# A change to a kernel

A Trainium2 kernel in raw Bass. Each change is traced through the code before it is run; then its result is given, and at the end why.

## The inputs

From the reference program:

~~~python
kernel_name = 'mk_prb_d1_jaxref_r4_421ae0'
_drawn_inputs = setup_inputs
def setup_inputs(seed: int=0):
    np.random.seed(seed)
    _w = jnp.asarray
    def _L0_attn_setup():
        import jax, jax.numpy as jnp
        import numpy as np
        D_MODEL = 256
        N_HEADS = 16
        HEAD_DIM = D_MODEL // N_HEADS
        BUCKET = 64
        key = jax.random.key(seed)
        k1, k2, k3 = jax.random.split(key, 3)
        B, T = (4, 1024)
        x = jax.random.normal(k1, (B, T, D_MODEL), dtype=jnp.float32)
        W_qkv = jax.random.normal(k2, (3 * D_MODEL, D_MODEL), dtype=jnp.float32) * D_MODEL ** (-0.5)
        W_out = jax.random.normal(k3, (D_MODEL, D_MODEL), dtype=jnp.float32) * D_MODEL ** (-0.5)
        return {'x': x, 'W_qkv': W_qkv, 'W_out': W_out}
    _L0_attn_in = _L0_attn_setup()
    def _L0_ffn_setup():
        import jax, jax.numpy as jnp
        import numpy as np
        BLOCK = 16
        _GRID = jnp.array([0.0, 0.5, 1.0, 1.5, 2.0, 3.0, 4.0, 6.0], dtype=jnp.float32)
        _MID = jnp.array([0.25, 0.75, 1.25, 1.75, 2.5, 3.5, 5.0], dtype=jnp.float32)
        def fp4_quant_dequant(x):
            shape = x.shape
            xb = x.reshape(shape[:-1] + (shape[-1] // BLOCK, BLOCK))
            scale = jnp.max(jnp.abs(xb), axis=-1, keepdims=True) / 6.0
            scale = jnp.maximum(scale, jnp.float32(1e-12))
            xn = xb / scale
            idx = jnp.searchsorted(_MID, jnp.abs(xn))
            q = _GRID[idx] * jnp.sign(xn) * scale
            return q.reshape(shape)
        def fp4_linear(x, w):
            xq = fp4_quant_dequant(x)
            wq = fp4_quant_dequant(w)
            return jnp.einsum('bsk,nk->bsn', xq, wq)
        key = jax.random.key(seed)
        k1, k2, k3, k4 = jax.random.split(key, 4)
        H, I = (256, 704)
        x = jax.random.normal(k1, (4, 1024, H), dtype=jnp.float32)
        w_gate = jax.random.normal(k2, (I, H), dtype=jnp.float32) * 0.02
        w_up = jax.random.normal(k3, (I, H), dtype=jnp.float32) * 0.02
        w_down = jax.random.normal(k4, (H, I), dtype=jnp.float32) * 0.02
        return {'x': x, 'w_gate': w_gate, 'w_up': w_up, 'w_down': w_down}
    _L0_ffn_in = _L0_ffn_setup()
    _d = {'L0_attn_x': _L0_attn_in['x'], 'L0_attn_W_qkv': _L0_attn_in['W_qkv'], 'L0_attn_W_out': _L0_attn_in['W_out'], 'L0_ffn_w_gate': _L0_ffn_in['w_gate'], 'L0_ffn_w_up': _L0_ffn_in['w_up'], 'L0_ffn_w_down': _L0_ffn_in['w_down']}
    _x0 = _d['L0_attn_x']
    _d['L0_attn_x'] = jax.random.normal(jax.random.fold_in(jax.random.key(seed), 1), (8, 2048, 256), dtype=_x0.dtype)
    del _x0
    return _d
def setup_inputs(seed=0):
    import zlib
    import numpy as np
    out = dict(_drawn_inputs(seed))
    spreads = {}
    factors = {}
    for name, (base, spread) in spreads.items():
        noise = np.random.default_rng([zlib.crc32(name.encode()), seed]).standard_normal(out[name].shape)
        drawn = base * np.exp(spread * noise) if base else spread * noise
        out[name] = jnp.asarray(drawn.astype(out[name].dtype))
    for name, factor in factors.items():
        out[name] = (out[name] * factor).astype(out[name].dtype)
    return out
~~~

## The kernel

This version passes the check below. Parts that the changes do not touch are left out, as marked.

~~~python
import concourse.bass as bass
from concourse import mybir
from contextlib import ExitStack
def linear_attention_fp4_ffn_block(nc, x, wqkv_t, wout_t, wgate, wup, wdown, out):
    fp32, fp16, bf16, i32, u16 = mybir.dt.float32, mybir.dt.float16, mybir.dt.bfloat16, mybir.dt.int32, mybir.dt.uint16
    ALU = mybir.AluOpType
    ACT = mybir.ActivationFunctionType
    AX = mybir.AxisListType
    ABSMAX = bass.bass_isa.ReduceOp.absmax
    P = 128
    NTOK, D = x.shape
    NT = NTOK // P
    NP = NT // 2
    HEADS, HD = 16, 16
    BUCKET = 64
    SEQ = 2048
    SEQ_TILES = SEQ // BUCKET
    KC = D // P
    HG = 2
    HH = HEADS // (2 * HG)
    VW = HH * HD
    HE = HD + 1
    CW = HH * HE
    SW = CW + HH
    F = wgate.shape[0]
    FH = F // 2
    BL = 16
    XB, FB = D // BL, F // BL
    HT = 2 * F // P
    FC = F // P
    FR = F - FC * P
    WR = 8
    WP = F // WR
    XS = 2.0 ** 11
    EPS = 1e-5
    SIX = 1.0 / 6.0
    TINY = 1e-12
    SIX_TIE = SIX * (1.0 + 2.5 * 2.0 ** -23)
    TIE = 1.0 - 2.0 ** -22
    UNTIE = 1.0 - 2.5 * 2.0 ** -23
    GRID16 = 1.5 * 2.0 ** 32
    SHRINK = 2.0 ** -3 * (1.0 + 1.5 * 2.0 ** -9)
    XCH = 8
    STORE_LAG = 3
    LOAD_LEAD = 4
    MATRICES = (("gate", WP, WR * D), ("up", WP, WR * D), ("down", P, KC * F))
    ctx = ExitStack()
    with ctx:
        def sb(name, shape, dt=fp32):
            return ctx.enter_context(nc.sbuf_tensor(name, shape, dt))
        def pb(name):
            return ctx.enter_context(nc.psum_tensor(name, [P, 512], fp32))
        def sem(name):
            return ctx.enter_context(nc.semaphore(name))
# ... lines 55 to 80 left out
        c_o = sb("c_o", [P, 1])
        c_d = sb("c_d", [P, 1])
        c_gu = sb("c_gu", [P, 1])
        h_floor = sb("h_floor", [P, 1])
        ident32 = sb("ident32", [P, P])
        ident16 = sb("ident16", [P, P], fp16)
        minus16 = sb("minus16", [P, P], fp16)
        mask = sb("mask", [P, 2, HH])
        zeros16 = sb("zeros16", [P, 2 * HG * CW], fp16)
        neg_half = sb("neg_half", [P, 1])
        var_mul = sb("var_mul", [P, 1])
        var_add = sb("var_add", [P, 1])
        xring = sb("xring", [P, XCH, 2, D])
        scratch = sb("scratch", [P, D], bf16)
        neg_mean = sb("neg_mean", [P, 2, 1])
        squares = sb("squares", [P, 2, 1])
        var_scaled = sb("var_scaled", [P, 2, 1])
        var_eps = sb("var_eps", [P, 2, 1])
        rstd = sb("rstd", [P, 2, 1])
        shift = sb("shift", [P, 2, 1])
        xn = sb("xn", [P, 2, D])
        xnt = sb("xnt", [P, 2, 2, D], fp16)
        qmax = sb("qmax", [P, 2, HEADS])
        qsh = sb("qsh", [P, 2, D])
        qexp = sb("qexp", [P, 2, D])
        qt = sb("qt", [P, 2, D])
        kexp = sb("kexp", [P, 2, D])
        vaug = sb("vaug", [P, 2, HG, 2, 2, CW])
# ... lines 109 to 140 left out
        tr32 = trp[:, 0:2 * P]
        tr16 = trp[:, 0:2 * P].bitcast(fp16)
        attp, downp = outp[:, 0:D], outp[:, D:2 * D]
        w_in = [sem(f"{name}_in") for name in ("gate", "up", "down", "qkv", "out")]
        x_in = sem("x_in")
        x_out = sem("x_out")
        pool_zero = sem("pool_zero")
        consts = sem("consts")
        minus_ready = sem("minus_ready")
        w_max = sem("w_max")
        factors = sem("factors")
        mat_step = [sem(f"{name}_step") for name, _, _ in MATRICES]
        mat_hi = [sem(f"{name}_hi") for name, _, _ in MATRICES]
        mat_lo = [sem(f"{name}_lo") for name, _, _ in MATRICES]
        proj_hi = sem("proj_hi")
        proj_lo = sem("proj_lo")
        prep_tr = sem("prep_tr")
        prep_ev = sem("prep_ev")
        mean_done = sem("mean_done")
        squares_done = sem("squares_done")
        rstd_step = sem("rstd_step")
        xn_done = sem("xn_done")
        xnt_tr = sem("xnt_tr")
        xnt_split = sem("xnt_split")
        xnt_less = sem("xnt_less")
        qkv_done = sem("qkv_done")
        q_max = sem("q_max")
        q_shift = sem("q_shift")
        q_exp = sem("q_exp")
        kv_done = sem("kv_done")
        qt_tr = sem("qt_tr")
        qt_done = sem("qt_done")
# ... lines 173 to 187 left out
        sp_turn = sem("sp_turn")
# ... lines 189 to 196 left out
        def after(t, per=1, nth=None):
            nth = per if nth is None else nth
            if isinstance(t, int):
                return 0 if t < 0 else NT * per if t >= NT else t * per + nth
            return t * per + nth
        def turned(t, par):
            return t * 8 + (16 - 8 * par)
        def begun(t):
            return not isinstance(t, int) or t >= 0
        def is_tile(t):
            return not isinstance(t, int) or 0 <= t < NT
        def pairs_of(ap):
            return ap.rearrange("p (o b i) -> p o b i", o=1, i=1).broadcast_to([P, BL // 2, ap.shape[1], 2])
        def twice(ap):
            return ap.rearrange("p (b i) -> p b i", i=1).broadcast_to([P, ap.shape[1], 2])
        def over_pairs(ap):
            return ap.rearrange("p (o c) -> p o c", o=1).broadcast_to([P, BL // 2, ap.shape[1]])
        block = ctx.enter_context(nc.Block())
        @block.sync
        def _(sp):
# ... lines 217 to 222 left out
            SP_N = SEQ_TILES // 2
            halves = [slice(s * BUCKET, (s + 1) * BUCKET) for s in range(2)]
            def load(q, n):
                i = q * SP_N + n
                if not isinstance(i, int) or i >= 1:
                    sp.wait_ge(x_in, i * 32)
                sp.sem_inc(sp_turn, 1)
                if not isinstance(i, int) or i >= XCH:
                    sp.wait_ge(x_out, (i - XCH + 1) * 32)
                sp.sem_inc(sp_turn, 1)
                for s in range(2):
                    sp.dma_start(xring[halves[s], n % XCH, :, :], x_dram[q, n, s]).then_inc(x_in, 16)
            def store(q, n):
                i = q * SP_N + n
                if not isinstance(i, int) or i >= 1:
                    sp.wait_ge(x_out, i * 32)
                sp.sem_inc(sp_turn, 1)
                sp.wait_ge(o_step, (i + 1) * 4)
                sp.sem_inc(sp_turn, 1)
                for s in range(2):
                    sp.dma_start(out_dram[q, n, s], xring[halves[s], n % XCH, :, :]).then_inc(x_out, 16)
            def turn_xq(t, par):
                if not is_tile(t):
                    return
                sp.wait_ge(xq_step, after(t, 6))
                sp.sem_inc(sp_turn, 1)
                if begun(t - 2):
                    sp.wait_ge(gu_done, after(t - 2, 2))
                sp.sem_inc(sp_turn, 1)
                sp.dma_start_transpose(xqt[:, par, :, :].rearrange("p s (c k) -> p (s c) k", k=P),
                                       xq_s[:, par, :, :].rearrange("p s k -> p (s k)")).then_inc(xqt_done[par], 16)
            def turn_h(t, par):
                if not is_tile(t):
                    return
                sp.wait_ge(hq_step, after(t, 9))
                sp.sem_inc(sp_turn, 1)
                if begun(t - 2):
                    sp.wait_ge(proj_done, after(t - 2))
                sp.sem_inc(sp_turn, 1)
                sp.dma_start_transpose(hqt[:, par, :, :], hq_s[:, par, :]).then_inc(hqt_done[par], 16)
            def turn_att(t, par):
                if not is_tile(t):
                    return
                sp.wait_ge(att_lo, after(t))
                sp.sem_inc(sp_turn, 1)
                if begun(t - 2):
                    sp.wait_ge(proj_done, after(t - 2))
                sp.sem_inc(sp_turn, 1)
                sp.dma_start_transpose(att_t[:, par, :, :].rearrange("p s (c k) -> p (s c) k", k=P),
                                       att_s[:, par, :, :].rearrange("p s k -> p (s k)")).then_inc(att_turned[par], 16)
            def turn(i):
                for d in range(2):
                    turn_xq(2 * i + d + 1, 1 - d)
                    turn_att(2 * i + d - 1, 1 - d)
                    turn_h(2 * i + d - 1, 1 - d)
            def pair(q, n, loads=True, stores=True):
                turn(q * SP_N + n)
                if loads:
                    load(*((q, n + LOAD_LEAD) if not isinstance(n, int) or n + LOAD_LEAD < SP_N else (q + 1, n + LOAD_LEAD - SP_N)))
                if stores:
                    store(*((q, n - STORE_LAG) if not isinstance(n, int) or n >= STORE_LAG else (q - 1, n - STORE_LAG + SP_N)))
            last = NT // SEQ_TILES - 1
            for n in range(LOAD_LEAD):
                load(0, n)
            turn(-1)
            for n in range(STORE_LAG):
                pair(0, n, stores=False)
            for n in range(STORE_LAG, 2 * LOAD_LEAD):
                pair(0, n)
            with sp.Fori(2 * LOAD_LEAD, SP_N - LOAD_LEAD) as n:
                pair(0, n)
# ... lines 294 to 309 left out
        def _(pool):
            nc.gpsimd.memset(ident32[:, :], 0.0).then_inc(pool_zero, 1)
            nc.gpsimd.memset(mask[:, :, :], 1.0).then_inc(pool_zero, 1)
            nc.gpsimd.memset(neg_half[:, :], -0.5).then_inc(pool_zero, 1)
            nc.gpsimd.memset(zeros16[:, :], 0.0).then_inc(pool_zero, 1)
            nc.gpsimd.memset(vaug[:, :, :, :, :, :], 0.0).then_inc(pool_zero, 1)
            nc.gpsimd.memset(var_mul[:, :], 1.0 / D * XS ** -2).then_inc(pool_zero, 1)
            nc.gpsimd.memset(var_add[:, :], EPS * XS ** -2).then_inc(pool_zero, 1)
            nc.gpsimd.memset(snap[:, :, :, :, :], 0.0).then_inc(pool_zero, 1)
            pool.wait_ge(pool_zero, 8)
            nc.gpsimd.affine_select(out=ident32[:, :], in_=ident32[:, :], compare_op=ALU.not_equal, fill=1.0,
                                    base=0, pattern=[[-1, P]], channel_multiplier=1).then_inc(pool_zero, 1)
            nc.gpsimd.affine_select(out=mask[:, :, :], in_=mask[:, :, :], compare_op=ALU.is_ge, fill=0.0, base=0,
                                    pattern=[[-VW, 2], [-HD, HH]], channel_multiplier=1).then_inc(pool_zero, 1)
            pool.wait_ge(pool_zero, 10)
            nc.gpsimd.affine_select(out=mask[:, :, :], in_=mask[:, :, :], compare_op=ALU.is_ge, fill=0.0, base=HD - 1,
                                    pattern=[[VW, 2], [HD, HH]], channel_multiplier=-1).then_inc(pool_zero, 1)
            pool.wait_ge(pool_zero, 11)
            nc.gpsimd.tensor_copy(ident16[:, :], ident32[:, :]).then_inc(consts, 1)
            for s in range(2):
                pool.wait_ge(consts, 1 + s)
                nc.gpsimd.memset(vaug[s * BUCKET:(s + 1) * BUCKET, :, :, :, s, HD:CW:HE], 1.0).then_inc(consts, 1)
            pool.wait_ge(consts, 3)
            nc.gpsimd.tensor_tensor(minus16[:, :], zeros16[:, 0:P], ident16[:, :], ALU.subtract).then_inc(minus_ready, 1)
            for g in range(HG):
                for s in range(2):
                    nc.gpsimd.tensor_copy(snap[:, g, s, :, CW:SW], mask[:, :, :]).then_inc(consts, 1)
            def low_att(t, par):
                if not is_tile(t):
                    return
                pool.wait_ge(att_hi, after(t))
                nc.gpsimd.tensor_tensor(att_s[:, par, 1, :], att[:, par, :], att_s[:, par, 0, :], ALU.subtract)\
                    .then_inc(att_lo, 1)
            def rstd_of(t, par):
                if not is_tile(t):
                    return
                pool.wait_ge(squares_done, after(t))
                if begun(t - 2):
                    pool.wait_ge(xn_done, after(t - 2))
                nc.gpsimd.tensor_tensor(var_scaled[:, par, :], squares[:, par, :], var_mul[:, :], ALU.mult)\
                    .then_inc(rstd_step, 1)
                pool.wait_ge(rstd_step, after(t, 4, 1))
                nc.gpsimd.tensor_tensor(var_eps[:, par, :], var_scaled[:, par, :], var_add[:, :], ALU.add)\
                    .then_inc(rstd_step, 1)
                pool.wait_ge(rstd_step, after(t, 4, 2))
                nc.gpsimd.tensor_tensor(rstd[:, par, :], var_eps[:, par, :], neg_half[:, :], ALU.pow)\
                    .then_inc(rstd_step, 1)
                pool.wait_ge(rstd_step, after(t, 4, 3))
                pool.wait_ge(mean_done, after(t))
                nc.gpsimd.tensor_tensor(shift[:, par, :], neg_mean[:, par, :], rstd[:, par, :], ALU.mult)\
                    .then_inc(rstd_step, 1)
            def step(n, d):
                k, par, odd = 2 * n + d, d, 1 - d
                low_att(k - 1, odd)
                rstd_of(k + 4, par)
            step(-2, 0)
            step(-2, 1)
            pool.wait_ge(w_max, 6)
            nc.gpsimd.partition_all_reduce(gmax[:, :], amax[:, :], P, ABSMAX).then_inc(consts, 1)
            step(-1, 0)
            step(-1, 1)
# ... lines 371 to 380 left out
        def _(act):
            def high_rows(m):
                act.wait_ge(mat_step[m], 10)
                nc.scalar.activation(q_rows[0:WP, m, 0, :], mat_mid[m][:, :], ACT.Copy).then_inc(mat_hi[m], 1)
            def high_cols():
                act.wait_ge(mat_step[2], 10)
                for i in range(2):
                    nc.scalar.activation(q_cols[:, :, i * F:(i + 1) * F], mat_mid[2][:, :].rearrange("p (c k) -> p c k", k=F),
                                         ACT.Copy).then_inc(mat_hi[2], 1)
            def copy_rows(m):
                for part in range(2):
                    for c in range(KC):
                        i = m * 4 + part * 2 + c
                        act.wait_ge(prep_tr, i + 1)
                        nc.scalar.activation((w_gate, w_up)[m][:, part, c, :], prep_banks[i % 4][:, :].bitcast(fp16)[:, 0:F],
                                             ACT.Copy).then_inc(prep_ev, 1)
            def mean_waits(n, d):
                t = 2 * n + d
                if not is_tile(t):
                    return
                act.wait_ge(x_in, (n + d // 2 + 1) * 32)
                if begun(t - 1):
                    act.wait_ge(squares_done, after(t - 1))
                if begun(t - 2):
                    act.wait_ge(rstd_step, after(t - 2, 4))
            def mean_of(n, d):
                t = 2 * n + d
                if not is_tile(t):
                    return
                nc.scalar.activation(scratch[:, :], xring[:, (n + d // 2) % XCH, d % 2, :], ACT.Copy, scale=-1.0 / D,
                                     accum_out=neg_mean[:, d % 2, :]).then_inc(mean_done, 1)
            def squares_wait(t):
                if not is_tile(t):
                    return
                act.wait_ge(mean_done, after(t))
            def squares_of(n, d):
                t = 2 * n + d
                if not is_tile(t):
                    return
                nc.scalar.activation(scratch[:, :], xring[:, (n + d // 2) % XCH, d % 2, :], ACT.Square,
                                     bias=neg_mean[:, d % 2, :], accum_out=squares[:, d % 2, :])\
                    .then_inc(squares_done, 1)
            def normalise_waits(t):
                if not is_tile(t):
                    return
                act.wait_ge(rstd_step, after(t, 4))
                if begun(t - 2):
                    act.wait_ge(xnt_tr, after(t - 2))
                if begun(t - 2):
                    act.wait_ge(xq_step, after(t - 2, 6, 3))
            def normalise(n, d):
                if not is_tile(2 * n + d):
                    return
                nc.scalar.activation(xn[:, d % 2, :], xring[:, (n + d // 2) % XCH, d % 2, :], ACT.Identity,
                                     bias=shift[:, d % 2, :], scale=rstd[:, d % 2, :]).then_inc(xn_done, 1)
            def split_xnt(t, par, part):
                if not is_tile(t):
                    return
                act.wait_ge((xnt_tr, xnt_less)[part], after(t))
                if part == 0 and begun(t - 2):
                    act.wait_ge(qkv_done, after(t - 2))
                nc.scalar.activation(xnt[:, par, part, :], tr32, ACT.Copy).then_inc(xnt_split, 1)
            def exp_k(t, par):
                if not is_tile(t):
                    return
                kv = unit[par][0]
                act.wait_ge(qkv_done, after(t))
                act.wait_ge(ctx_done, 1 + after(t - 2))
                nc.scalar.activation(kexp[:, par, :], kv[:, 0:D], ACT.Exp, scale=c_q[:, :]).then_inc(kv_done, 1)
                for s in range(2):
                    rows = slice(s * BUCKET, (s + 1) * BUCKET)
                    nc.scalar.activation(vaug[rows, par, :, :, s, :].rearrange("p g f (h e) -> p (g f) h e", e=HE)[:, :, :, 0:HD],
                                         kv[rows, D:2 * D].rearrange("p (o h e) -> p o h e", h=HH, e=HD), ACT.Copy,
                                         scale=2.0 ** -19).then_inc(kv_done, 1)
            def exp_q(t, par):
                if not is_tile(t):
                    return
                act.wait_ge(q_shift, after(t))
                if begun(t - 2):
                    act.wait_ge(qt_tr, after(t - 2))
                nc.scalar.activation(qexp[:, par, :], qsh[:, par, :], ACT.Exp, scale=c_q[:, :]).then_inc(q_exp, 1)
            def copy_qt(t, par):
                if not is_tile(t):
                    return
                act.wait_ge(qt_tr, after(t))
                if begun(t - 2):
                    act.wait_ge(num_done, after(t - 2))
                nc.scalar.activation(qt[:, par, :], tr32, ACT.Copy).then_inc(qt_done, 1)
            def high_att(t, par):
                if not is_tile(t):
                    return
                act.wait_ge(att_step, after(t, 4))
                if begun(t - 2):
                    act.wait_ge(att_turned[par], turned(t - 2, par))
                nc.scalar.activation(att_s[:, par, 0, :], att[:, par, :], ACT.Copy).then_inc(att_hi, 1)
            def tanh_gate(t, half, par):
                if not is_tile(t):
                    return
                act.wait_ge(gu_done, after(t, 2, half + 1))
                if begun(t - 1):
                    act.wait_ge(ga_done, after(t - 1, 2, half + 1))
                nc.scalar.activation(th[:, half, :], unit[(par + half) % 2][0][:, 0:FH], ACT.Tanh, scale=c_g[:, :])\
                    .then_inc(tanh_done, 1)
            def scales_x(t):
                if not is_tile(t):
                    return
                act.wait_ge(xq_step, after(t, 6, 2))
                nc.scalar.activation(xs_hi[:, :].rearrange("p (b i) -> p b i", i=2), twice(xblk[:, 1, :]), ACT.Copy)\
                    .then_inc(x_scaled, 1)
            def factor_of_row(t, par):
                if not is_tile(t):
                    return
                act.wait_ge(hq_step, after(t, 9, 4))
                if begun(t - 2):
                    act.wait_ge(o_step, after(t - 2, 2))
                nc.scalar.activation(c_row[:, par, :], hrow[:, 1, :], ACT.Copy, scale=c_d[:, :]).then_inc(c_row_done, 1)
            def scales_h(t):
                if not is_tile(t):
                    return
                act.wait_ge(hq_step, after(t, 9, 5))
                nc.scalar.activation(hs_hi[:, :].rearrange("p (b i) -> p b i", i=2), twice(hblk[:, 1, :]), ACT.Copy,
                                     scale=hrow[:, 2, :]).then_inc(h_scaled, 1)
# ... lines 503 to 516 left out
            def step(n, d):
                k, par, odd = 2 * n + d, d, 1 - d
                high_att(k - 1, odd)
                exp_k(k + 1, odd)
                exp_q(k + 1, odd)
                scales_x(k + 2)
                scales_h(k - 1)
                tanh_gate(k, 0, par)
                split_xnt(k + 2, par, 0)
                normalise_waits(k + 3)
                mean_waits(n, d + 4)
                split_xnt(k + 2, par, 1)
                tanh_gate(k, 1, par)
                factor_of_row(k - 1, odd)
                normalise(n, d + 3)
                mean_of(n, d + 4)
                squares_wait(k + 4)
                copy_qt(k + 1, odd)
                squares_of(n, d + 4)
                snapshot(k + 1)
            for i in range(2):
                act.dma_start(raw_up[i:WP:2, :, :], wup.rearrange("(o i b) k -> i b o k", o=WR, i=2)[i]).then_inc(w_in[1], 16)
            step(-2, 0)
            step(-2, 1)
            for n, (w, dst) in enumerate(((raw_qkv, w_qkv), (raw_out, w_out))):
                act.wait_ge(factors, 8)
                nc.scalar.activation(dst[:, 0, :, :], w[:, :, :], ACT.Copy, scale=wscale[:, n:n + 1]).then_inc(proj_hi, 1)
            step(-1, 0)
            high_rows(0)
# ... lines 546 to 551 left out
            for i, (dst, parts) in enumerate(((w_down_cat[:, 0:4, :], P), (w_down_cat[:, 4:8, :], P),
# ... lines 553 to 555 left out
                src = prep_banks[i % 4][:, :].bitcast(fp16)[0:parts, 0:dst.shape[1] * D]
                nc.scalar.activation(dst, src.rearrange("k (m n) -> k m n", n=D), ACT.Copy).then_inc(prep_ev, 1)
            for n in range(0, 2):
                for d in range(2):
# ... lines 560 to 567 left out
        def _(dve):
            def by_rows(m, i, ap):
                return ap.rearrange("p (r o i b) -> p i r o b", i=2, o=BL // 2, b=(XB, XB, FB)[m])[:, i]
            def by_pairs(m, i, ap):
                return ap.rearrange("p (r o b i) -> p i r o b", i=2, o=BL // 2, b=(XB, XB, FB)[m])[:, i]
            def in_steps(m, ap):
                return ap.rearrange("p (r o c) -> p r o c", o=BL // 2, c=2 * (XB, XB, FB)[m])
            def per_block(m, i):
                _, rows, width = MATRICES[m]
                return wblk[0:rows, m, i, 0:width // BL]
            def spread(m, i):
                _, rows, width = MATRICES[m]
                nb = (XB, XB, FB)[m]
                return per_block(m, i).rearrange("p (r o b) -> p r o b", o=1, b=nb)\
                    .broadcast_to([rows, width // BL // nb, BL // 2, nb])
            def doubled(ap):
                return ap.rearrange("p (b i) -> p b i", i=1).broadcast_to([ap.shape[0], ap.shape[1], 2])
            def block_max_w(m):
                nb = (XB, XB, FB)[m]
                dve.wait_ge(w_in[m], (32, 32, 16)[m])
                nc.vector.tensor_reduce(per_block(m, 0).rearrange("p (r b) -> p r b", b=nb),
                                        mat_val[m].rearrange("p (r j b) -> p r b j", j=BL, b=nb), AX.X, ALU.max,
                                        apply_absolute_value=True).then_inc(mat_step[m], 1)
            def scales_w(m, i):
                dve.wait_ge(mat_step[m], i + 1)
                if i == 0:
                    nc.vector.tensor_scalar(per_block(m, 1), per_block(m, 0), SIX, TINY, ALU.mult, ALU.max)\
                        .then_inc(mat_step[m], 1)
                if i == 1:
                    nc.vector.reciprocal(per_block(m, 2), per_block(m, 1)).then_inc(mat_step[m], 1)
                if i == 2:
                    nc.vector.tensor_scalar(per_block(m, 2), per_block(m, 2), TIE * 2.0 ** -11, None, ALU.mult)\
                        .then_inc(mat_step[m], 1)
            def over_scales_w(m):
                dve.wait_ge(mat_step[m], 4)
                for i in range(2):
                    nc.vector.tensor_tensor(by_pairs(m, i, mat_mid[m][:, :]), by_rows(m, i, mat_val[m]), spread(m, 2), ALU.mult)\
                        .then_inc(mat_step[m], 1)
# ... lines 606 to 625 left out
            def low_rows(m):
                dve.wait_ge(mat_hi[m], 1)
                nc.vector.tensor_tensor(q_rows[0:WP, m, 1, :], mat_mid[m][:, :], q_rows[0:WP, m, 0, :], ALU.subtract)\
                    .then_inc(mat_lo[m], 1)
            def low_cols():
                dve.wait_ge(mat_hi[2], 1)
                nc.vector.tensor_tensor(q_cols[:, :, 2 * F:3 * F], mat_mid[2][:, :].rearrange("p (c k) -> p c k", k=F),
                                        q_cols[:, :, 0:F], ALU.subtract).then_inc(mat_lo[2], 1)
            def low_projection(n):
                w, dst = ((raw_qkv, w_qkv), (raw_out, w_out))[n]
                dve.wait_ge(proj_hi, n + 1)
                nc.vector.scalar_tensor_tensor(dst[:, 1, :, :], w[:, :, :], wscale[:, n:n + 1], dst[:, 0, :, :], ALU.mult,
                                               ALU.subtract).then_inc(proj_lo, 1)
            def max_q(t, par):
                if not is_tile(t):
                    return
                dve.wait_ge(qkv_done, after(t))
                nc.vector.tensor_reduce(qmax[:, par, :], unit[par][1][:, 0:D].rearrange("p (h e) -> p h e", e=HD),
                                        AX.X, ALU.max).then_inc(q_max, 1)
# ... lines 645 to 678 left out
            def gate_h(t, half, par):
                if not is_tile(t):
                    return
                dve.wait_ge(tanh_done, after(t, 2, half + 1))
                if begun(t - 1):
                    dve.wait_ge(h_done, after(t - 1, 2, half + 1))
                nc.vector.scalar_tensor_tensor(ga[:, half, :], th[:, half, :], 1.0,
                                               unit[(par + half) % 2][0][:, 0:FH], ALU.add, ALU.mult)\
                    .then_inc(ga_done, 1)
            def times_up(t, half, par):
                if not is_tile(t):
                    return
                dve.wait_ge(ga_done, after(t, 2, half + 1))
                if begun(t - 2):
                    dve.wait_ge(hq_step, after(t - 2, 9, 6))
                nc.vector.tensor_tensor(h[:, par, half * FH:(half + 1) * FH], ga[:, half, :],
                                        unit[(par + half) % 2][1][:, 0:FH], ALU.mult).then_inc(h_done, 1)
            def block_max_h(t, par):
                if not is_tile(t):
                    return
                dve.wait_ge(h_done, after(t, 2))
                nc.vector.tensor_reduce(hblk[:, 0, :], h[:, par, :].rearrange("p (o b i) -> p b o i", b=FB, i=2), AX.XY, ALU.max,
                                        apply_absolute_value=True).then_inc(hq_step, 1)
            def block_max_x(t, par):
                if not is_tile(t):
                    return
                dve.wait_ge(xn_done, after(t))
                nc.vector.tensor_reduce(xblk[:, 0, :], xn[:, par, :].rearrange("p (b j) -> p b j", j=BL), AX.X, ALU.max,
                                        apply_absolute_value=True).then_inc(xq_step, 1)
            def hx_after(u, nth):
                return u * 3 + nth
            def block_scales(t, u):
                if is_tile(u):
                    dve.wait_ge(xq_step, after(u, 6, 1))
                    nc.vector.tensor_scalar(xblk[:, 1, :], xblk[:, 0, :], SIX_TIE * 2.0 ** 11, XS * TINY * 2.0 ** 11, ALU.mult, ALU.max)\
                        .then_inc(xq_step, 1)
                if is_tile(t):
                    dve.wait_ge(hq_step, after(t, 9, 1))
                    nc.vector.tensor_scalar(hblk[:, 1, :], hblk[:, 0, :], SIX_TIE * 2.0 ** 11, h_floor[:, :], ALU.mult, ALU.max)\
                        .then_inc(hq_step, 1)
# ... lines 719 to 728 left out
            def row_scale(t):
                if is_tile(t):
                    dve.wait_ge(hq_step, after(t, 9, 3))
                    if begun(t - 1):
                        dve.wait_ge(c_row_done, after(t - 1))
                    nc.vector.tensor_scalar(hrow[:, 1, :], hrow[:, 0, :], 2.0 ** -23, None, ALU.mult)\
                        .then_inc(hq_step, 1)
            def over_row(t):
                if not is_tile(t):
                    return
                dve.wait_ge(hq_step, after(t, 9, 4))
                nc.vector.reciprocal(hrow[:, 2, :], hrow[:, 1, :]).then_inc(hq_step, 1)
            def over_scales_h(t, par):
                if not is_tile(t):
                    return
                dve.wait_ge(hx_step, hx_after(t + 3, 1))
                rows = lambda ap: ap.rearrange("p (o b i) -> p o b i", b=FB, i=2)
                nc.vector.tensor_tensor(rows(hx_v[:, 0:F]), rows(h[:, par, :]), pairs_of(hblk[:, 2, :]), ALU.mult)\
                    .then_inc(hq_step, 1)
            def over_scales_x(t, par):
                if not is_tile(t):
                    return
                dve.wait_ge(hx_step, hx_after(t, 1))
                nc.vector.tensor_tensor(hx_v[:, F:F + D].rearrange("p (o b i) -> p o b i", b=XB, i=2),
                                        xn[:, par, :].rearrange("p (b o i) -> p o b i", b=XB, i=2),
                                        pairs_of(xblk[:, 2, :]), ALU.mult).then_inc(xq_step, 1)
# ... lines 755 to 824 left out
            def step(n, d):
                k, par, odd = 2 * n + d, d, 1 - d
                scale_x(k + 1, odd)
                block_max_x(k + 2, par)
                block_max_h(k - 1, odd)
                block_scales(k - 1, k + 2)
                max_q(k + 1, odd)
                over_one(k - 1, k + 2)
                row_scale(k - 1)
                shift_q(k + 1, odd)
                over_row(k - 1)
                over_scales_h(k - 1, odd)
                over_scales_x(k + 2, par)
                round_hx(k - 1, k + 2, 0)
                add_up(n, d - 3, 0)
                round_hx(k - 1, k + 2, 1)
                add_up(n, d - 3, 1)
                gate_h(k, 0, par)
                low_scales(k - 1, k + 2)
                times_up(k, 0, par)
                attention(k, par, 0)
                scale_h(k - 1, odd, 0)
                attention(k, par, 1)
                scale_h(k - 1, odd, 1)
                attention(k, par, 2)
                gate_h(k, 1, par)
                attention(k, par, 3)
                times_up(k, 1, par)
# ... lines 853 to 855 left out
            nc.vector.tensor_reduce(amax[:, 0:1], raw_qkv[:, :, :].rearrange("p c n -> p (c n)"), AX.X, ALU.max,
                                    apply_absolute_value=True).then_inc(w_max, 1)
            dve.wait_ge(w_in[4], 16)
            nc.vector.tensor_reduce(amax[:, 1:2], raw_out[:, :, :].rearrange("p c n -> p (c n)"), AX.X, ALU.max,
                                    apply_absolute_value=True).then_inc(w_max, 1)
            for m in range(3):
                if m == 2:
# ... lines 863 to 914 left out
            for n in range(NP - 2, NP + 2):
                for d in range(2):
                    step(n, d)
        @block.tensor
        def _(pe):
            pe.wait_ge(consts, 7)
            pe.wait_ge(minus_ready, 1)
            def clear_context():
                nc.tensor.matmul(ctxp[:, 0:2 * HG * CW], zeros16[:, 0:P], zeros16[:, :], start=True, stop=True,
                                 skip_group_check=True).then_inc(ctx_done, 1)
            def three_passes(outs, stat_hi, stat_lo, hi, lo, first, last):
                for o, m in zip(outs, hi):
                    nc.tensor.matmul(o, stat_hi, m, start=first, stop=False)
                for o, m in zip(outs, lo):
                    nc.tensor.matmul(o, stat_hi, m, start=False, stop=False)
                for o, m in zip(outs, hi):
                    end = nc.tensor.matmul(o, stat_lo, m, start=False, stop=last)
                return end
            def transpose_xn(t, par):
                if not is_tile(t):
                    return
                pe.wait_ge(xn_done, after(t))
                if begun(t - 2):
                    pe.wait_ge(qt_done, after(t - 2))
                elif t > 0:
                    pe.wait_ge(xnt_split, after(t - 1, 2))
                for c in range(KC):
                    last = nc.tensor.matmul(tr32[:, c * P:(c + 1) * P], xn[:, par, c * P:(c + 1) * P], ident32[:, :],
                                            start=(c == 0), stop=False, is_transpose=True, skip_group_check=True)
                last.then_inc(xnt_tr, 1)
            def less_xn(t, par):
                if not is_tile(t):
                    return
                pe.wait_ge(xnt_split, after(t, 2, 1))
                nc.tensor.matmul(tr32, minus16[:, :], xnt[:, par, 0, :], start=False, stop=True, skip_group_check=True)\
                    .then_inc(xnt_less, 1)
            def project_qkv(t, par):
                if not is_tile(t):
                    return
                pe.wait_ge(xnt_split, after(t, 2))
                if begun(t - 2):
                    pe.wait_ge(h_done, after(t - 2, 2, 1))
                outs = (unit[par][0][:, :], unit[par][1][:, 0:D])
                for c in range(KC):
                    hi, lo = ((w_qkv[:, s, c, D:3 * D], w_qkv[:, s, c, 0:D]) for s in range(2))
                    last = three_passes(outs, xnt[:, par, 0, c * P:(c + 1) * P], xnt[:, par, 1, c * P:(c + 1) * P],
                                        hi, lo, c == 0, c == KC - 1)
                last.then_inc(qkv_done, 1)
            def transpose_q(t, par):
                if not is_tile(t):
                    return
                pe.wait_ge(q_exp, after(t))
                pe.wait_ge(xnt_split, after(t + 1, 2))
                for c in range(KC):
                    last = nc.tensor.transpose(tr32[:, c * P:(c + 1) * P], qexp[:, par, c * P:(c + 1) * P],
                                               ident32[:, :])
                last.then_inc(qt_tr, 1)
            def bucket(t, par, clears):
                if not is_tile(t):
                    return
                pe.wait_ge(snap_done, after(t, 2 * HH))
                pe.wait_ge(qt_done, after(t))
                if begun(t - 1):
                    pe.wait_ge(att_step, after(t - 1, 4))
                for g in range(HG):
                    for s in range(2):
                        rows = slice(s * BUCKET, (s + 1) * BUCKET)
                        last = nc.tensor.matmul(nump[rows, g * 2 * SW:(g + 1) * 2 * SW],
                                                qt[:, par, g * P + s * BUCKET:g * P + (s + 1) * BUCKET],
                                                snap[:, g, s, :, :].rearrange("p f c -> p (f c)"), start=True, stop=True)
                last.then_inc(num_done, 1)
                if clears:
                    clear_context()
                    return
                pe.wait_ge(kv_done, after(t, 3))
                for g in range(HG):
                    for f in range(2):
                        last = nc.tensor.matmul(ctxp[f * VW:(f + 1) * VW, g * 2 * CW:(g + 1) * 2 * CW],
                                                kexp[:, par, g * P + f * VW:g * P + (f + 1) * VW],
                                                vaug[:, par, g, f, :, :].rearrange("p s c -> p (s c)"),
                                                start=False, stop=False, skip_group_check=True)
                last.then_inc(ctx_done, 1)
            def gate_up(t, half, par, chunks=range(KC)):
                if not is_tile(t):
                    return
                gate, up = unit[(par + half) % 2]
                pe.wait_ge(xqt_done[par], turned(t, par))
                if half == 0:
                    if begun(t - 1) and 0 in chunks:
                        pe.wait_ge(h_done, after(t - 1, 2))
                elif 0 in chunks:
                    pe.wait_ge(q_shift, after(t + 1))
                    pe.wait_ge(kv_done, after(t + 1, 3))
                cols = slice(half * FH, (half + 1) * FH)
                for c in chunks:
                    hi, lo = ((w_gate[:, s, c, cols], w_up[:, s, c, cols]) for s in range(2))
                    last = three_passes((gate[:, 0:FH], up[:, 0:FH]), xqt[:, par, 0, c * P:(c + 1) * P],
                                        xqt[:, par, 1, c * P:(c + 1) * P], hi, lo, c == 0, c == KC - 1)
                if KC - 1 in chunks:
                    last.then_inc(gu_done, 1)
            def project_att(t, par):
                if not is_tile(t):
                    return
                pe.wait_ge(att_turned[par], turned(t, par))
                if begun(t - 1):
                    pe.wait_ge(o_step, after(t - 1, 2))
                for c in range(KC):
                    three_passes((attp,), att_t[:, par, 0, c * P:(c + 1) * P], att_t[:, par, 1, c * P:(c + 1) * P],
                                 (w_out[:, 0, c, :],), (w_out[:, 1, c, :],), c == 0, c == KC - 1)
            def project_h(t, par):
                if not is_tile(t):
                    return
                pe.wait_ge(hqt_done[par], turned(t, par))
                for m in range(HT):
                    nc.tensor.matmul(downp, hqt[:, par, m, :], w_down_cat[:, m, :], start=(m == 0), stop=False)
                    if m < FC:
                        nc.tensor.matmul(downp, hqt[:, par, m, :], w_down_lo[:, m, :], start=False, stop=False)
                nc.tensor.matmul(downp, hqt[0:FR, par, FC, :], w_down_lo[0:FR, FC, :], start=False, stop=True)\
                    .then_inc(proj_done, 1)
            def step(n, d, ends=False):
                k, par, odd = 2 * n + d, d, 1 - d
                project_qkv(k + 1, odd)
                bucket(k, par, ends)
                gate_up(k, 0, par)
                transpose_xn(k + 2, par)
                gate_up(k, 1, par, (0,))
                less_xn(k + 2, par)
                gate_up(k, 1, par, (1,))
                transpose_q(k + 1, odd)
                project_att(k - 2, par)
                project_h(k - 2, par)
            clear_context()
            step(-2, 0)
            step(-2, 1)
            step(-1, 0)
            for n in range(2):
# ... lines 1051 to 1053 left out
                for part in range(2):
                    pe.wait_ge((mat_hi, mat_lo)[part][n], 1)
                    for c in range(KC):
                        i = n * 4 + part * 2 + c
# ... lines 1058 to 1060 left out
                        for r in range(WR):
                            last = nc.tensor.transpose(bank[:, r * WP:(r + 1) * WP],
                                                       q_rows[0:WP, n, part, r * D + c * P:r * D + (c + 1) * P],
                                                       ident16[0:WP, 0:WP])
                        last.then_inc(prep_tr, 1)
            pe.wait_ge(mat_hi[2], 2)
            lo0 = 2 * F
            for i, starts in enumerate(([m * P for m in range(0, 4)], [m * P for m in range(4, 8)],
# ... lines 1069 to 1075 left out
                for m, at in enumerate(starts):
                    for c in range(KC):
                        last = nc.tensor.transpose(bank[0:width, m * D + c * P:m * D + (c + 1) * P],
                                                   q_cols[:, c, at:at + width], ident16[:, :])
                last.then_inc(prep_tr, 1)
            pe.wait_ge(proj_lo, 2)
            pe.wait_ge(prep_ev, 14)
# ... lines 1083 to 1098 left out
def kernel(L0_attn_x, L0_attn_W_qkv, L0_attn_W_out, L0_ffn_w_gate, L0_ffn_w_up, L0_ffn_w_down):
# ... lines 1100 to 1102 left out
    B, T, D = L0_attn_x.shape
    BL = 16
    def block_minor(w):
        w = np.asarray(w)
        return w.reshape(w.shape[0], -1, BL).transpose(0, 2, 1).reshape(w.shape)
    def rows_block_minor(w):
        return block_minor(np.asarray(w).T).T
# ... lines 1110 to 1119 left out
    args = [nc.dram_tensor(name, a.shape, mybir.dt.float32, kind="ExternalInput").ap() for name, a in arrays.items()]
    out = nc.dram_tensor("out", (B * T, D), mybir.dt.float32, kind="ExternalOutput").ap()
# ... lines 1122 to 1125 left out
~~~

## The check

Each version is built for the chip and then run in the instruction-level simulator with its race detector on. The run must end, and the outputs must be finite and agree with the reference within bounds. A version can fail by a data race, a semaphore race, a deadlock, NaN or inf, wrong values, a read of memory that it has not written, or a refusal by the build. The simulator fills memory that was never written with NaN and refuses most reads of bytes that still belong to an earlier tile. The race detector takes semaphore waits and drains, with what follows from them, as order. Queue order serves between TensorE's matmuls and transposes, except in the row-tile case below; on another engine it does not order a compute instruction's write after an earlier compute instruction's read, whatever the distance. It also counts as data races, when nothing orders them, two engines on one PSUM bank and 32-partition quadrant, reads included; two matmuls from different row tiles of one tiling mode into one bank and quadrant; and two Pool instructions in which different Q7 cores both read or both write the same 16 partitions, the cores being counted from each operand's start partition. A wait on an engine's compute instruction covers its earlier compute instructions. Most reads of SBUF or PSUM bytes last written under another tensor's name are refused, padding included.

## Change 1, to the kernel above

~~~diff
--- before.py
+++ after.py
@@ -84,7 +84,6 @@
         h_floor = sb("h_floor", [P, 1])
         ident32 = sb("ident32", [P, P])
         ident16 = sb("ident16", [P, P], fp16)
-        minus16 = sb("minus16", [P, P], fp16)
         mask = sb("mask", [P, 2, HH])
         zeros16 = sb("zeros16", [P, 2 * HG * CW], fp16)
         neg_half = sb("neg_half", [P, 1])
@@ -99,6 +98,7 @@
         rstd = sb("rstd", [P, 2, 1])
         shift = sb("shift", [P, 2, 1])
         xn = sb("xn", [P, 2, D])
+        xn_s = sb("xn_s", [P, 2, 2, D], fp16)
         xnt = sb("xnt", [P, 2, 2, D], fp16)
         qmax = sb("qmax", [P, 2, HEADS])
         qsh = sb("qsh", [P, 2, D])
@@ -146,7 +146,6 @@
         x_out = sem("x_out")
         pool_zero = sem("pool_zero")
         consts = sem("consts")
-        minus_ready = sem("minus_ready")
         w_max = sem("w_max")
         factors = sem("factors")
         mat_step = [sem(f"{name}_step") for name, _, _ in MATRICES]
@@ -160,9 +159,9 @@
         squares_done = sem("squares_done")
         rstd_step = sem("rstd_step")
         xn_done = sem("xn_done")
-        xnt_tr = sem("xnt_tr")
-        xnt_split = sem("xnt_split")
-        xnt_less = sem("xnt_less")
+        xn_hi = sem("xn_hi")
+        xn_lo = sem("xn_lo")
+        xn_turned = [sem(f"xn_turned{par}") for par in range(2)]
         qkv_done = sem("qkv_done")
         q_max = sem("q_max")
         q_shift = sem("q_shift")
@@ -270,11 +269,22 @@
                 sp.sem_inc(sp_turn, 1)
                 sp.dma_start_transpose(att_t[:, par, :, :].rearrange("p s (c k) -> p (s c) k", k=P),
                                        att_s[:, par, :, :].rearrange("p s k -> p (s k)")).then_inc(att_turned[par], 16)
+            def turn_xn(t, par):
+                if not is_tile(t):
+                    return
+                sp.wait_ge(xn_lo, after(t))
+                sp.sem_inc(sp_turn, 1)
+                if begun(t - 2):
+                    sp.wait_ge(qkv_done, after(t - 2))
+                sp.sem_inc(sp_turn, 1)
+                sp.dma_start_transpose(xnt[:, par, :, :].rearrange("p s (c k) -> p (s c) k", k=P),
+                                       xn_s[:, par, :, :].rearrange("p s k -> p (s k)")).then_inc(xn_turned[par], 16)
             def turn(i):
                 for d in range(2):
                     turn_xq(2 * i + d + 1, 1 - d)
                     turn_att(2 * i + d - 1, 1 - d)
                     turn_h(2 * i + d - 1, 1 - d)
+                    turn_xn(2 * i + d + 3, 1 - d)
             def pair(q, n, loads=True, stores=True):
                 turn(q * SP_N + n)
                 if loads:
@@ -284,6 +294,9 @@
             last = NT // SEQ_TILES - 1
             for n in range(LOAD_LEAD):
                 load(0, n)
+            turn_xn(0, 0)
+            turn_xn(1, 1)
+            turn_xn(2, 0)
             turn(-1)
             for n in range(STORE_LAG):
                 pair(0, n, stores=False)
@@ -330,7 +343,6 @@
                 pool.wait_ge(consts, 1 + s)
                 nc.gpsimd.memset(vaug[s * BUCKET:(s + 1) * BUCKET, :, :, :, s, HD:CW:HE], 1.0).then_inc(consts, 1)
             pool.wait_ge(consts, 3)
-            nc.gpsimd.tensor_tensor(minus16[:, :], zeros16[:, 0:P], ident16[:, :], ALU.subtract).then_inc(minus_ready, 1)
             for g in range(HG):
                 for s in range(2):
                     nc.gpsimd.tensor_copy(snap[:, g, s, :, CW:SW], mask[:, :, :]).then_inc(consts, 1)
@@ -340,6 +352,11 @@
                 pool.wait_ge(att_hi, after(t))
                 nc.gpsimd.tensor_tensor(att_s[:, par, 1, :], att[:, par, :], att_s[:, par, 0, :], ALU.subtract)\
                     .then_inc(att_lo, 1)
+            def low_xn(t, par):
+                if not is_tile(t):
+                    return
+                pool.wait_ge(xn_hi, after(t))
+                nc.gpsimd.tensor_tensor(xn_s[:, par, 1, :], xn[:, par, :], xn_s[:, par, 0, :], ALU.subtract).then_inc(xn_lo, 1)
             def rstd_of(t, par):
                 if not is_tile(t):
                     return
@@ -361,6 +378,7 @@
             def step(n, d):
                 k, par, odd = 2 * n + d, d, 1 - d
                 low_att(k - 1, odd)
+                low_xn(k + 3, odd)
                 rstd_of(k + 4, par)
             step(-2, 0)
             step(-2, 1)
@@ -425,7 +443,7 @@
                     return
                 act.wait_ge(rstd_step, after(t, 4))
                 if begun(t - 2):
-                    act.wait_ge(xnt_tr, after(t - 2))
+                    act.wait_ge(xn_lo, after(t - 2))
                 if begun(t - 2):
                     act.wait_ge(xq_step, after(t - 2, 6, 3))
             def normalise(n, d):
@@ -433,13 +451,13 @@
                     return
                 nc.scalar.activation(xn[:, d % 2, :], xring[:, (n + d // 2) % XCH, d % 2, :], ACT.Identity,
                                      bias=shift[:, d % 2, :], scale=rstd[:, d % 2, :]).then_inc(xn_done, 1)
-            def split_xnt(t, par, part):
-                if not is_tile(t):
-                    return
-                act.wait_ge((xnt_tr, xnt_less)[part], after(t))
-                if part == 0 and begun(t - 2):
-                    act.wait_ge(qkv_done, after(t - 2))
-                nc.scalar.activation(xnt[:, par, part, :], tr32, ACT.Copy).then_inc(xnt_split, 1)
+            def high_xn(t, par):
+                if not is_tile(t):
+                    return
+                act.wait_ge(xn_done, after(t))
+                if begun(t - 2):
+                    act.wait_ge(xn_turned[par], turned(t - 2, par))
+                nc.scalar.activation(xn_s[:, par, 0, :], xn[:, par, :], ACT.Copy).then_inc(xn_hi, 1)
             def exp_k(t, par):
                 if not is_tile(t):
                     return
@@ -522,14 +540,13 @@
                 scales_x(k + 2)
                 scales_h(k - 1)
                 tanh_gate(k, 0, par)
-                split_xnt(k + 2, par, 0)
                 normalise_waits(k + 3)
                 mean_waits(n, d + 4)
-                split_xnt(k + 2, par, 1)
                 tanh_gate(k, 1, par)
                 factor_of_row(k - 1, odd)
                 normalise(n, d + 3)
                 mean_of(n, d + 4)
+                high_xn(k + 3, odd)
                 squares_wait(k + 4)
                 copy_qt(k + 1, odd)
                 squares_of(n, d + 4)
@@ -918,7 +935,6 @@
         @block.tensor
         def _(pe):
             pe.wait_ge(consts, 7)
-            pe.wait_ge(minus_ready, 1)
             def clear_context():
                 nc.tensor.matmul(ctxp[:, 0:2 * HG * CW], zeros16[:, 0:P], zeros16[:, :], start=True, stop=True,
                                  skip_group_check=True).then_inc(ctx_done, 1)
@@ -930,28 +946,10 @@
                 for o, m in zip(outs, hi):
                     end = nc.tensor.matmul(o, stat_lo, m, start=False, stop=last)
                 return end
-            def transpose_xn(t, par):
-                if not is_tile(t):
-                    return
-                pe.wait_ge(xn_done, after(t))
-                if begun(t - 2):
-                    pe.wait_ge(qt_done, after(t - 2))
-                elif t > 0:
-                    pe.wait_ge(xnt_split, after(t - 1, 2))
-                for c in range(KC):
-                    last = nc.tensor.matmul(tr32[:, c * P:(c + 1) * P], xn[:, par, c * P:(c + 1) * P], ident32[:, :],
-                                            start=(c == 0), stop=False, is_transpose=True, skip_group_check=True)
-                last.then_inc(xnt_tr, 1)
-            def less_xn(t, par):
-                if not is_tile(t):
-                    return
-                pe.wait_ge(xnt_split, after(t, 2, 1))
-                nc.tensor.matmul(tr32, minus16[:, :], xnt[:, par, 0, :], start=False, stop=True, skip_group_check=True)\
-                    .then_inc(xnt_less, 1)
             def project_qkv(t, par):
                 if not is_tile(t):
                     return
-                pe.wait_ge(xnt_split, after(t, 2))
+                pe.wait_ge(xn_turned[par], turned(t, par))
                 if begun(t - 2):
                     pe.wait_ge(h_done, after(t - 2, 2, 1))
                 outs = (unit[par][0][:, :], unit[par][1][:, 0:D])
@@ -964,7 +962,8 @@
                 if not is_tile(t):
                     return
                 pe.wait_ge(q_exp, after(t))
-                pe.wait_ge(xnt_split, after(t + 1, 2))
+                if begun(t - 1):
+                    pe.wait_ge(qt_done, after(t - 1))
                 for c in range(KC):
                     last = nc.tensor.transpose(tr32[:, c * P:(c + 1) * P], qexp[:, par, c * P:(c + 1) * P],
                                                ident32[:, :])
@@ -1036,10 +1035,7 @@
                 project_qkv(k + 1, odd)
                 bucket(k, par, ends)
                 gate_up(k, 0, par)
-                transpose_xn(k + 2, par)
-                gate_up(k, 1, par, (0,))
-                less_xn(k + 2, par)
-                gate_up(k, 1, par, (1,))
+                gate_up(k, 1, par)
                 transpose_q(k + 1, odd)
                 project_att(k - 2, par)
                 project_h(k - 2, par)
~~~

### Trace

Step 1. Hunks in order.
- `minus16` removed; `xn_s` [128,2,2,256] fp16 added in SBUF.
- `minus_ready`, `xnt_tr`, `xnt_split`, `xnt_less` removed; `xn_hi`, `xn_lo`, `xn_turned[0..1]` added.
- SP: `turn_xn` added; `turn(i)` gains `turn_xn(2 * i + d + 3, 1 - d)`; the prelude gains `turn_xn(0, 0)`, `turn_xn(1, 1)`, `turn_xn(2, 0)` before `turn(-1)`.
- Pool: the `minus16` write removed; `low_xn` added, called with k+3 before `rstd_of`.
- ACT: `normalise_waits` waits on `xn_lo`; `split_xnt` replaced by `high_xn(k + 3, odd)` after `mean_of`.
- PE: the `minus_ready` wait, `transpose_xn` and `less_xn` removed; `project_qkv` waits on `xn_turned`; `transpose_q` waits on `qt_done` of t-1; `gate_up(k, 1, par)` is unsplit.

Step 2. Space and legality. `xn_s` costs 2*2*256*2 = 2048 bytes per partition and `minus16` frees 256, a small growth. The Pool subtraction takes fp32 and fp16 SBUF operands and gives fp16, and touches no PSUM. The transpose is 2-byte, writes SBUF and is issued from SP, an HWDGE queue; 128 partitions is a multiple of 16. The Trainium skill's DMA page asks for these things. All crossbar transposes remain on SP, so there is one stream. Nothing stands here.

Step 3. Does `xn_s` have a writer and a guard? `high_xn(t)` writes plane 0 after `act.wait_ge(xn_done, after(t))`. `low_xn(t)` writes plane 1 after `pool.wait_ge(xn_hi, after(t))`. `turn_xn` reads both after `xn_lo`, and `xn_lo` follows `xn_hi`. For reuse, `act.wait_ge(xn_turned[par], turned(t - 2, par))` protects plane 0, and Pool inherits that order through `xn_hi`. The guard holds provided each count of 16 stands for one particular tile.

Step 4. Is `xn` safe against being overwritten? `normalise(t)` waits for `xn_lo` of t-2. Pool had waited for `xn_hi` of t-2, so both the ACT read and the Pool read are finished. The DVE readers keep `xq_step, after(t - 2, 6, 3)`, unchanged. Closed by those two waits.

Step 5. Count of `turned`. Parity 0: t=0 gives 0+16 = 16, t=2 gives 16+16 = 32. Parity 1: t=1 gives 8+8 = 16, t=3 gives 24+8 = 32. The arithmetic therefore expects exactly one 16-increment per tile of each parity.

Step 6. How many transposes does SP issue per tile? By hand, the prelude issues t=0, t=1 and t=2. Then `turn(-1)` runs with i=-1. At d=0, `turn_xq(-1)`, `turn_att(-3)` and `turn_h(-3)` return, and `turn_xn(2*(-1)+0+3, 1)` is `turn_xn(1, 1)`. At d=1, `turn_xq(0, 0)` is issued, the att and h calls at -2 return, and `turn_xn(-2+1+3, 0)` is `turn_xn(2, 0)`. Next `turn(0)` gives t=3 and t=4. So tiles 1 and 2 are transposed twice. Does `is_tile` stop it? It tests `0 <= t < NT`; 1 and 2 both pass.

Step 7. Are the two transposes of tile 1 ordered? The first waits for `xn_lo` >= 2; `begun(-1)` is false, so there is no `qkv_done` wait. Then `turn_xn(2, 0)` waits for `xn_lo` >= 3 and `qkv_done` >= 1. The second `turn_xn(1, 1)` again waits only for `xn_lo` >= 2. Both write all of `xnt[:, 1, :, :]`. Does `qkv_done` >= 1 carry the first one's completion? It is raised by `project_qkv(0)`, which waits on `xn_turned[0]`, not `xn_turned[1]`. `xn_lo` 3 comes from `low_xn(2)` after `high_xn(2)`, which also waits on `xn_turned[0]`. ACT's first wait on `xn_turned[1]` is in `high_xn(3)`, later. So nothing orders the second write after the first. Being on one queue does not help: the Trainium skill's DMA page says two DMAs through the same engine are not ordered in their writes, only the completion semaphore orders them.

Step 8. Does PE's read of that buffer collide too? `project_qkv(1)` reads `xnt[:, 1]` after `xn_turned[1]` >= 16. The first transpose alone meets it, or a mixture of both. The second transpose writes with no wait on `qkv_done` for tile 1, so read and write are unordered. Both copies carry the same bytes, since `high_xn(3)` comes after a wait on `xn_turned[1]`, but the overlap is still a race.

Step 9. Later counts. `xn_turned[1]` stands at 32 after tile 1 twice, so `project_qkv(3)`, which waits for 32, may run before tile 3's transpose. On parity 0, tile 0 gives 16 and tile 2 twice brings 48; the wait of tile 4 is 48, so it passes early as well. Every later tile is one transpose short. The second tile-2 transpose likewise waits only for `xn_lo` >= 3 and `qkv_done` >= 1 and rewrites `xnt[:, 0]` unordered with its first.

Step 10. Could a hang come first? `turn_xn(2, 0)` in the prelude needs `qkv_done` 1, from `project_qkv(0)` in PE step(-1,1). That needs `xn_turned[0]` = 16, issued earlier on SP, and weights. The x loads for tiles 0 to 7 precede these calls. `high_xn(2)` needs `normalise(2)`, whose `xn_lo` and `xq_step` waits concern tile 0. No circle through SP shows. Surplus increments release waits and do not block them.

Step 11. Remaining places. Removed PE waits: `transpose_q(t)` writes `tr32` after `qt_done(t-1)`, which is ACT's read of the previous contents. `q_exp` covers its input. The wait `consts` 7 still covers `ident16`, `zeros16` and the `snap` columns. In the steady step, SP issues `turn_xn(k+3)` after `qkv_done(k+1)`, raised at the head of PE step k, so no circle appears.

Step 12. Weighing. The duplicated transposes are on every schedule, fixed by the Python calls. First met is the second write to `xnt[:, 1]`, unordered with the first write and with PE's read: a data race. The ambiguous `xn_turned` waits amount to a semaphore race and are the nearest rival; stale values would follow only if the run got further. The forecast is a data race.

Verdict before the run: it fails with a data race (chance of passing: 3 in 100).

### Result

The version failed with a data race.

~~~text
RaceCondition: Single-core race (core 0)
WRITE(xnt) without proper synchronization with prior op WRITE(xnt) that updates xn_turned1 to 16, but this WRITE only waited on xn_turned1 >= 0. Both are SDMA packets (numbered per (queue, engine) ring, over the whole run, in the order their producers registered them): prior is packets on HWDGE queue of SP (qSPDynamicHW) engines 0,1,2,3,4,5,6,7,8,9,10,11,12,13,14,15 (#14 on engine 0); current is packets on HWDGE queue of SP (qSPDynamicHW) engines 0,1,2,3,4,5,6,7,8,9,10,11,12,13,14,15 (#16 on engine 0): the two DMAs spray these bytes over their engines differently (or the simulator does not kno [cut]
Prior Instruction I-83 :  SP DmaTransposeAnt out=[dt.float16@xnt_set+512:[[1024, 128], [128, 4], [1, 128]]] in=[dt.float16@xn_s_set+512:[[1024, 128], [1, 512]]] tile_src_rows=16 tile_src_cols=128  update:S[xn_turned1]+=16
Current Instruction I-92 :  SP DmaTransposeAnt out=[dt.float16@xnt_set+512:[[1024, 128], [128, 4], [1, 128]]] in=[dt.float16@xn_s_set+512:[[1024, 128], [1, 512]]] tile_src_rows=16 tile_src_cols=128  update:S[xn_turned1]+=16
~~~

## Trying a fix

Steps 6 and 7 found it: I-83 is the prelude's `turn_xn(1, 1)`, I-92 the copy from `turn(-1)`, both writing `xnt` at +512 and raising `xn_turned1`. Each tile needs one transpose; `turn(-1)` already issues tiles 1 and 2, so both prelude copies must go.

~~~diff
--- before.py
+++ after.py
@@ -296,6 +296,4 @@
                 load(0, n)
             turn_xn(0, 0)
-            turn_xn(1, 1)
-            turn_xn(2, 0)
             turn(-1)
             for n in range(STORE_LAG):
~~~

Tile 0 comes from the prelude, tiles 1 and 2 from `turn(-1)`, and 2i+3 and 2i+4 from each `turn(i)`: one increment of 16 per tile, as `turned` expects. Tile 2 now queues behind `turn_xq(0, 0)`, whose inputs need only tile 0's transpose, so no circle appears. Each write of `xnt` from tile 2 on waits for `qkv_done` of t-2. The remaining risk is an order through the removed PE waits that a left-out line relied on. Chance of passing: 85 in 100.

The patched version passed the check.

The pass bears out one transpose per tile; that each later `turn(i)` is called once rests partly on left-out lines of the SP block. The patched version was not run on a chip. The patch cures the fault and gives up only the issue of tile 2's transpose ahead of `turn_xq(0, 0)`. No other printed place needs mending. Two phrases are too strong. "both prelude copies must go": skipping those calls in `turn(-1)` would serve too (not run). "need only tile 0's transpose": no printed wait leading to `xq_step` of tile 0 needs any transpose.

## Why change 1 failed

The deciding rule is on the Trainium skill's DMA page: one queue or engine does not order a later DMA's write after an earlier one's; waiting for the earlier DMA's full completion count does.

Before the change `xnt` was written on ACT by `split_xnt`, once for each tile and part, after `act.wait_ge(qkv_done, after(t - 2))`. That wait put each write after PE's reads of the previous tile in the slot.

A chip would be exposed too (not run): `project_qkv(3)` may read `xnt` before tile 3 has landed.

The trace in hindsight. The forecast was right. Step 6 decided it, by expanding `turn(-1)` into tiles 1 and 2. Step 7 then showed that no wait between the copies covers `xn_turned[1]`; the message confirms that pair.

Step 8 gives a reason that does not carry in "Both copies carry the same bytes, since `high_xn(3)` comes after a wait on `xn_turned[1]`". That wait is for turned(1, 1) = 8 + 8 = 16, which the first copy alone meets, so that wait alone does not show that the second copy has finished reading `xn_s`.

The early-passing counts of step 9 recount correctly: 32 for tile 3, 48 for tile 4. The patched version lacks the surplus increments behind them, and the failing run stopped before they could show.

To carry over. When a change adds a per-tile DMA both to a prelude and to a shared helper, expand the helper's first calls with real indices and check that each tile is issued exactly once. The queue does not order a repeated DMA's writes after the first one's, and its extra increments shift every later count on that semaphore.
